# A change to a kernel

A Trainium2 kernel in Tile for eight cores. Each change is traced through the code before it is run; then its result is given, and at the end why.

## The inputs

From the reference program:

~~~python
kernel_name = 'mk_xattn_ffn_d2_seqx_r4_c03969'
~~~

The reference program's inputs, by name, type and shape, before any split over the cores:

~~~text
x: bfloat16 [64, 128, 256]
ctx_1024: bfloat16 [64, 128, 256]
L0_xattn_igate_w: bfloat16 [4, 768]
L0_xattn_igate_b: bfloat16 [4]
L0_xattn_fgate_w: bfloat16 [4, 768]
L0_xattn_fgate_b: bfloat16 [4]
L0_xattn_out_w: bfloat16 [256]
L0_ffn_weight: bfloat16 [256, 256]
L1_xattn_Wq: bfloat16 [256, 256]
L1_xattn_Wkv: bfloat16 [256, 512]
L1_ffn_w_gate: bfloat16 [1024, 256]
L1_ffn_w_up: bfloat16 [1024, 256]
L1_ffn_w_down: bfloat16 [256, 1024]
~~~

## The kernel

This version passes the check below. Lines that stand in the diff are not repeated here, as marked.

~~~python
import numpy as np
from concourse import mybir
from concourse.libnrt import get_dma_mask_from_physical, logical_to_physical_core_id
A = mybir.AluOpType
F = mybir.ActivationFunctionType
X = mybir.AxisListType
ET = mybir.EngineType
BF = mybir.dt.bfloat16
F32 = mybir.dt.float32
F16 = mybir.dt.float16
NB = 8
S = 128
E = 256
NH = 4
DH = 64
INNER = 1024
LN_EPS = 1e-5
NEG = -1.0e30
R16 = 1536.0
R8 = 192.0
def input_shard_spec():
    shard = (("core_a", "core_b", "hbm"), None, None)
    return {"x": shard, "ctx_1024": shard}
def _phys(arm, rank):
    base = arm.logical - arm.logical % 8
    return logical_to_physical_core_id(base + rank, arm.node_id_4, trn_type="TRN2")
def _mask(arm, src, dst):
    return get_dma_mask_from_physical(_phys(arm, src), _phys(arm, dst))
def kernel(tc, ins, outs):
    nc = tc.nc
    V, AC, PL, PE, SP = nc.vector, nc.scalar, nc.gpsimd, nc.tensor, nc.sync
    with tc.sbuf_pool(name="sb", bufs=1) as sb, tc.psum_pool(name="ps", bufs=1) as pp:
        def T(name, shape, dt=BF):
            return sb.tile(shape, dt, name=name)
        def R(tag, shape, dt=BF, bufs=2):
            return sb.tile(shape, dt, name=tag, tag=tag, bufs=bufs)
# ... lines 37 to 62 stand in the diff
        SP.dma_start(out=wq[:], in_=ins["L1_xattn_Wq"].rearrange("(k p) i -> p k i", p=128))
        wkv = T("wkv", [128, 2, 2 * E])
        SP.dma_start(out=wkv[:], in_=ins["L1_xattn_Wkv"].rearrange("(k p) i -> p k i", p=128))
        wo = T("wo", [128, E])
        SP.dma_start(out=wo[:], in_=ins["L0_xattn_out_w"][:].rearrange("(o e) -> o e", o=1).broadcast_to([128, E]))
        wg = T("wg", [128, 8, E])
        SP.dma_start(out=wg[:], in_=ins["L1_ffn_w_gate"].rearrange("(k p) i -> p k i", p=128))
        wu = T("wu", [128, 8, E])
# ... lines 71 to 85 stand in the diff
                         fill=NEG, base=0, channel_multiplier=-1)
        ind = T("ind", [64, 32])
        V.tensor_copy(ind[0:32], idb[0:32, 0:32])
# ... lines 89 to 170 stand in the diff
        V.tensor_copy(asp[0:32], al[:])
        V.tensor_tensor(asp[32:64], al[:], asp[0:32], A.subtract)
        msp = T("msp", [64, 128])
        V.tensor_copy(msp[0:32], mx[:])
# ... lines 175 to 239 stand in the diff
                for j in range(2):
# ... lines 241 to 258 stand in the diff
            for r in range(2):
                for i, b in enumerate(bs):
                    o2 = dd[:, r, i * 256:(i + 1) * 256]
                    PE.matmul(o2.rearrange("p (j s) -> p j s", j=2), lhsT=idb[:], rhs=cm[:].unsqueeze(1).broadcast_to([128, 2, 128]),
                              start=(i == 0), stop=False, skip_group_check=True)
                    for j in range(2):
                        row = 4 * b + 2 * j + r
                        o1 = dd[:, r, i * 256 + j * 128:i * 256 + (j + 1) * 128]
                        PE.matmul(o1, lhsT=asp[:], rhs=ind[:, row:row + 1].broadcast_to([64, 128]), start=False, stop=False, skip_group_check=True)
                        PE.matmul(o1, lhsT=indm[:, row:row + 1].broadcast_to([64, 128]), rhs=msp[:], start=False, stop=(i == 1 and j == 1), skip_group_check=True)
                        PE.matmul(qk[:, r, i * 256 + j * 128:i * 256 + (j + 1) * 128],
                                  lhsT=cT[64 * r:64 * r + 64, j, b], rhs=qT[64 * r:64 * r + 64, j, b],
                                  start=True, stop=True)
            de = R("r_de", [128, 2, 512])
            AC.activation(de[:], dd[:], F.Exp)
            cc_ = R("r_cc", [128, 2, 512])
            V.tensor_tensor(cc_[:], qk[:], de[:], A.mult)
            hp = mm2("hp")
            hv = hp[:, :, 0:NH * (DH + 1)].rearrange("p b (h d) -> p b h d", h=NH)
            for i, b in enumerate(bs):
                for h in range(NH):
                    j, r = h // 2, h % 2
                    PE.matmul(hv[:, i, h], lhsT=cc_[:, r, i * 256 + j * 128:i * 256 + (j + 1) * 128],
# ... lines 282 to 381 stand in the diff
                                  start=(k == 0), stop=(k == 1))
            sg = R("r_sg", [128, INNER])
            AC.activation(sg[:], gg[:].rearrange("p a b -> p (a b)"), F.Silu, scale=sgx[:, b:b + 1])
            p = R("r_p", [128, INNER])
            m1 = T(f"m1{b}", [128, 1], F32)
            V.tensor_tensor_reduce(p[:], sg[:], uu[:].rearrange("p a b -> p (a b)"), sux[:, b:b + 1], 1e-5,
                                   A.mult, A.max, accum_out=m1[:])
            jn = R("r_jn", [128, INNER])
            m2 = T(f"m2{b}", [128, 1], F32)
            V.tensor_scalar(jn[:], p[:], -1.0, m1[:], A.mult, A.max, accum_out=m2[:])
            qs = T(f"qp{b}", [128, 1], F32)
# ... lines 393 to 409 stand in the diff
        gat = T("gat", [128, 8, NB, E])
        ov = outs[0].rearrange("(c b) s e -> s c b e", c=8)
        with tc.collective(replica_groups=[list(range(8))], shared_outs=[gat[:]], sems=NB) as cc:
            for arm in tc.SwitchCoreId([ET.Pool, ET.SP], n=256):
                r = arm.logical % 8
                if r == 0:
                    cc.wait_entry_barrier(synchronizes=[gat[:]])
                    n = sum(bin(_mask(arm, i, 0)).count("1") for i in range(1, 8))
                    for b in range(NB):
                        cc.wait_inc(cc.sems[b], n, acquire=[gat[:, :, b]])
                        SP.dma_start(out=ov[:, 0, b], in_=ys[b][:])
                        SP.dma_start(out=ov[:, 1:8, b], in_=gat[:, 1:8, b])
                else:
                    for b in range(NB):
                        cc.remote_dma(gat[:, r, b], ys[b][:], remote_sem=cc.sems[b],
                                      pid=_phys(arm, 0) % 8, routing_id=arm.pa.rid,
                                      dma_engine_mask=_mask(arm, r, 0))
~~~

## The check

Each version is built for the chip and then run in the instruction-level simulator with its race detector on. The run must end, and the outputs must be finite and agree with the reference within bounds. A version can fail by a data race, a semaphore race, a deadlock, NaN or inf, wrong values, a read of memory that it has not written, or a refusal by the build. The simulator fills memory that was never written with NaN and refuses most reads of bytes that still belong to an earlier tile. Tile gives a tile its slot at its first write; tiles of one tag take their slots in the order in which the code first writes them, while other ready work may be reordered; a deadlock over slots is found when the kernel is built. The race detector takes semaphore waits and drains, with what follows from them, as order. Queue order serves between TensorE's matmuls and transposes, except in the row-tile case below; on another engine it does not order a compute instruction's write after an earlier compute instruction's read, whatever the distance. It also counts as data races, when nothing orders them, two engines on one PSUM bank and 32-partition quadrant, reads included; two matmuls from different row tiles of one tiling mode into one bank and quadrant; and two Pool instructions in which different Q7 cores both read or both write the same 16 partitions, the cores being counted from each operand's start partition. A wait on an engine's compute instruction covers its earlier compute instructions. Most reads of SBUF or PSUM bytes last written under another tensor's name are refused, padding included.

## Change 1, to the kernel above

~~~diff
--- before.py
+++ after.py
@@ -37,26 +37,24 @@
         def mm2(name="mm2", dt=F32):
             return pp.tile([128, 2, 512], dt, name=name, tag="mm2", bufs=3)
         def tp(name="tp", dt=BF):
-            return pp.tile([128, 8, 128], dt, name=name, tag="tp", bufs=1)
+            return pp.tile([128, 4, 128], dt, name=name, tag="b1", bufs=2)
         def sm(shape, name="sm", dt=F32):
-            return pp.tile(shape, dt, name=name, tag="sm", bufs=1)
+            return pp.tile(shape, dt, name=name, tag="b1", bufs=2)
         x = T("x", [128, NB, E])
         c = T("c", [128, NB, E])
         xr = ins["x"].rearrange("b s e -> s b e")
         cr = ins["ctx_1024"].rearrange("b s e -> s b e")
+        AC.dma_start(out=c[:, 0:4], in_=cr[:, 0:4])
+        SP.dma_start(out=x[:, 0:4], in_=xr[:, 0:4])
+        AC.dma_start(out=c[:, 4:8], in_=cr[:, 4:8])
+        SP.dma_start(out=x[:, 4:8], in_=xr[:, 4:8])
+        AC.preload_act_table_set("natural_log_exp_and_others")
         gw = T("gw", [8, 3 * E])
-        SP.dma_start(out=x[:, 0:4], in_=xr[:, 0:4])
-        AC.dma_start(out=c[:, 0:4], in_=cr[:, 0:4])
-        SP.dma_start(out=x[:, 4:8], in_=xr[:, 4:8])
-        AC.dma_start(out=c[:, 4:8], in_=cr[:, 4:8])
         SP.dma_start(out=gw[0:4], in_=ins["L0_xattn_igate_w"][:, :])
         SP.dma_start(out=gw[4:8], in_=ins["L0_xattn_fgate_w"][:, :])
-        gb = T("gb", [32, 2])
+        gb = T("gb", [1, 2, NH])
         for j, nm in enumerate(("L0_xattn_igate_b", "L0_xattn_fgate_b")):
-            for b in range(NB):
-                (SP if j else AC).dma_start(
-                    out=gb[4 * b:4 * b + 4, j:j + 1],
-                    in_=ins[nm][:].rearrange("(h o) -> h o", o=1))
+            SP.dma_start(out=gb[:, j], in_=ins[nm][:].rearrange("(o h) -> o h", o=1))
         wf = T("wf", [128, 2, E])
         SP.dma_start(out=wf[:], in_=ins["L0_ffn_weight"].rearrange("(k p) i -> p k i", p=128))
         wq = T("wq", [128, 2, E])
@@ -71,15 +69,14 @@
         SP.dma_start(out=wu[:], in_=ins["L1_ffn_w_up"].rearrange("(k p) i -> p k i", p=128))
         wd = T("wd", [128, 2, INNER])
         SP.dma_start(out=wd[:], in_=ins["L1_ffn_w_down"].rearrange("(k p) i -> p k i", p=128))
-        AC.preload_act_table_set("natural_log_exp_and_others")
         idb = T("idb", [128, 128])
-        V.memset(idb[:], 0.0)
+        PL.memset(idb[:], 0.0)
         PL.affine_select(idb[:], idb[:], pattern=[[-1, 128]], compare_op=A.not_equal,
                          fill=1.0, base=0, channel_multiplier=1)
+        id32 = T("id32", [128, 128], F32)
+        V.tensor_copy(id32[:], idb[:])
         idh = T("idh", [128, 128], F16)
         V.tensor_copy(idh[:], idb[:])
-        id32 = T("id32", [32, 32], F32)
-        V.tensor_copy(id32[:], idb[0:32, 0:32])
         cm = T("cm", [128, 128])
         V.memset(cm[:], 0.0)
         PL.affine_select(cm[:], cm[:], pattern=[[1, 128]], compare_op=A.is_ge,
@@ -89,82 +86,86 @@
         V.tensor_copy(ind[32:64], idb[32:64, 32:64])
         indm = T("indm", [64, 32])
         V.tensor_scalar(indm[:], ind[:], -1.0, None, A.mult)
+        cen = T("cen", [128, 128])
+        V.memset(cen[:], 0.0)
+        V.memset(cen[0:64, 0:64], -1.0 / DH)
+        V.memset(cen[64:128, 64:128], -1.0 / DH)
+        V.tensor_tensor(cen[:], cen[:], idb[:], A.add)
         ones32 = T("ones32", [128, 128], F32)
-        V.memset(ones32[:], 1.0)
-        mhalf = T("mhalf", [128, 32], F32)
-        V.memset(mhalf[:], -0.5)
-        gbf = T("gbf", [32, 2], F32)
-        V.tensor_copy(gbf[:], gb[:])
-        w1 = T("w1", [128, E])
-        V.tensor_scalar(w1[:], wo[:], 1.0, None, A.add)
-        def ln_stats(src, name, bs):
-            n = len(bs)
-            st = T(name + "_st", [128, n, 6], F32)
-            mv = T(name + "_mv", [128, n, 2], F32)
-            for i, b in enumerate(bs):
-                V.bn_stats(st[:, i], src[:, b])
-                V.bn_aggr(mv[:, i], st[:, i])
-            ve = T(name + "_ve", [128, n], F32)
-            rs = T(name + "_rs", [128, n], F32)
-            PL.tensor_scalar(ve[:], mv[:, :, 1], LN_EPS, None, A.add)
-            PL.tensor_tensor(rs[:], ve[:], mhalf[:, 0:n], A.pow)
-            return mv, rs
-        def transposes(dst, src, ident, evac):
-            n = src.shape[1]
+        PL.memset(ones32[:], 1.0)
+        oneb = T("oneb", [128, 128])
+        PL.memset(oneb[:], 1.0)
+        va = T("va", [128, NB, NH, DH + 1])
+        PL.memset(va[:, :, :, DH:DH + 1], 1.0)
+        wfa = T("wfa", [128, 2, E + 1])
+        PL.memset(wfa[:, :, E:E + 1], 1.0)
+        kTa = T("kTa", [128, 2, NB, S + 1])
+        PL.memset(kTa[:, :, :, S:S + 1], 1.0)
+        vv = T("vv", [128, NB, E + 1])
+        PL.memset(vv[:, :, E:E + 1], 1.0)
+        def rsqrt(dst, src, scale, bias):
+            AC.activation(dst, src, F.Ln, scale=scale, bias=bias)
+            AC.activation(dst, dst, F.Exp, scale=-0.5)
+        def transpose_in(src, ident):
             t = tp(dt=src.dtype)
             for k in range(2):
-                for b in range(n):
-                    PE.transpose(t[:, k * n + b], src[:, b, k * 128:(k + 1) * 128], ident[:])
-            evac(dst, t[:, 0:2 * n].rearrange("p (k b) s -> p k b s", k=2))
-        def v_copy(dst, src):
-            V.tensor_copy(dst, src)
+                for b in range(2):
+                    PE.transpose(t[:, k * 2 + b], src[:, b, k * 128:(k + 1) * 128], ident[:])
+            return t[:].rearrange("p (k b) s -> p k b s", k=2)
         def a_copy(dst, src):
             AC.activation(dst, src, F.Copy)
         q = T("q", [128, NB, E])
         qT = T("qT", [128, 2, NB, S])
         cT = T("cT", [128, 2, NB, S])
+        for g in range(4):
+            sl = slice(2 * g, 2 * g + 2)
+            a_copy(cT[:, :, sl], transpose_in(c[:, sl], idb))
         for g in range(2):
-            sl = slice(4 * g, 4 * g + 4)
-            mv, rs = ln_stats(x[:, sl], f"ln0{g}", range(4))
+            st = T(f"st{g}", [128, 4, 6], F32)
+            mv = T(f"mv{g}", [128, 4, 2], F32)
+            for i in range(4):
+                V.bn_stats(st[:, i], x[:, 4 * g + i])
+                V.bn_aggr(mv[:, i], st[:, i])
+            rs = T(f"rs{g}", [128, 4], F32)
+            rsqrt(rs[:], mv[:, :, 1], 1.0, LN_EPS)
             for i in range(4):
                 V.tensor_scalar(q[:, 4 * g + i], x[:, 4 * g + i], mv[:, i, 0:1], rs[:, i:i + 1],
                                 A.subtract, A.mult)
-            transposes(cT[:, :, sl], c[:, sl], idb, a_copy)
-            transposes(qT[:, :, sl], q[:, sl], idb, v_copy)
+            for h in range(2):
+                sl = slice(4 * g + 2 * h, 4 * g + 2 * h + 2)
+                V.tensor_copy(qT[:, :, sl], transpose_in(q[:, sl], idb))
         gt = sm([128, 6, 8], "gt", BF)
         for k in range(6):
             PE.transpose(gt[:, k], gw[:, k * 128:(k + 1) * 128], idb[0:8, 0:8])
         gts = T("gts", [128, 6, 8], F32)
-        AC.activation(gts[:], gt[:], F.Copy)
-        gpad = T("gpad", [128, 4, NB, 2, NB, NH])
-        V.memset(gpad[:], 0.0)
-        for k in range(4):
-            for b in range(NB):
-                dst = gpad[:, k, b, :, b]
-                if k < 2:
-                    PL.tensor_copy(dst, gts[:, k].rearrange("p (j h) -> p j h", j=2))
-                else:
-                    PL.tensor_tensor(dst, gts[:, k].rearrange("p (j h) -> p j h", j=2),
-                                     gts[:, k + 2].rearrange("p (j h) -> p j h", j=2), A.add)
-        gp = sm([64, 128], "gp")
-        first = True
+        V.tensor_copy(gts[:], gt[:])
+        gwt = T("gwt", [128, 4, 8])
+        V.tensor_copy(gwt[:, 0:2], gts[:, 0:2])
+        V.tensor_tensor(gwt[:, 2:4], gts[:, 2:4], gts[:, 4:6], A.add)
+        gps = sm([128, 2, NB, NH], "gps")
+        for j in range(2):
+            PE.matmul(gps[:, j], lhsT=oneb[0:1], rhs=gb[:, j].unsqueeze(1).broadcast_to([1, NB, NH]),
+                      start=(j == 0), stop=False, skip_group_check=True)
         for b in range(NB):
             for k in range(4):
                 src = cT[:, k - 2, b] if k >= 2 else qT[:, k, b]
-                PE.matmul(gp[:], lhsT=gpad[:, k, b].rearrange("p j r h -> p (j r h)"), rhs=src,
-                          start=first, stop=(b == NB - 1 and k == 3))
-                first = False
+                PE.matmul(gps[:, :, b], lhsT=src, rhs=gwt[:, k].rearrange("p (j h) -> p j h", j=2),
+                          start=False, stop=(b == NB - 1 and k == 3), skip_group_check=True)
+        gsb = T("gsb", [128, 64], F32)
+        V.tensor_copy(gsb[:], gps[:].rearrange("p j b h -> p (j b h)"))
+        gp = sm([64, 128], "gp")
+        PE.transpose(gp[:], gsb[:], id32[:])
         fab = T("fab", [32, 128], F32)
-        AC.activation(fab[:], gp[32:64], F.Abs, bias=gbf[:, 1:2])
+        AC.activation(fab[:], gp[32:64], F.Abs)
         AC.activation(fab[:], fab[:], F.Exp, scale=-1.0)
         AC.activation(fab[:], fab[:], F.Ln, bias=1.0)
         fmn = T("fmn", [32, 128], F32)
-        V.tensor_scalar(fmn[:], gp[32:64], gbf[:, 1:2], 0.0, A.add, A.min)
+        V.tensor_scalar(fmn[:], gp[32:64], 0.0, None, A.min)
         cs = T("cs", [32, 129], F32)
         V.memset(cs[:, 0:1], 0.0)
         V.tensor_tensor_scan(cs[:, 1:129], fmn[:], fab[:], 0.0, A.add, A.subtract)
         al = T("al", [32, 128], F32)
-        V.scalar_tensor_tensor(al[:], gp[0:32], gbf[:, 0:1], cs[:, 0:128], A.add, A.subtract)
+        V.tensor_tensor(al[:], gp[0:32], cs[:, 0:128], A.subtract)
         mx = T("mx", [32, 128], F32)
         V.tensor_tensor_scan(mx[:], al[:], al[:], -3.0e38, A.max, A.max)
         asp = T("asp", [64, 128])
@@ -175,65 +176,64 @@
         V.tensor_tensor(msp[32:64], mx[:], msp[0:32], A.subtract)
         en = T("en", [32, 128], F32)
         V.tensor_tensor(en[:], cs[:, 1:129], mx[:], A.add)
-        V.tensor_scalar(en[:], en[:], -1.0, 40.0, A.mult, A.min)
+        V.tensor_scalar(en[:], en[:], -1.0, 25.0, A.mult, A.min)
         AC.activation(en[:], en[:], F.Exp)
         ent = sm([128, 32], "ent")
-        PE.transpose(ent[:], en[:], id32[:])
+        PE.transpose(ent[:], en[:], id32[0:32, 0:32])
         e8 = T("e8", [128, 32], F32)
         AC.activation(e8[:], ent[:], F.Copy, scale=8.0, bias=8.0e-8)
-        va = T("va", [128, NB, NH, DH + 1])
-        V.memset(va[:], 1.0)
-        vs = T("vs", [128, NB * NH], F32)
-        V.tensor_reduce(vs[:], c[:].rearrange("p b (h d) -> p (b h) d", h=NH), axis=X.X, op=A.add)
-        PL.tensor_scalar(vs[:], vs[:], 1.0 / DH, None, A.mult)
-        PL.tensor_tensor(va[:].rearrange("p b h d -> p (b h) d")[:, :, 0:DH],
-                         c[:].rearrange("p b (h d) -> p (b h) d", h=NH),
-                         vs[:].unsqueeze(2).broadcast_to([128, NB * NH, DH]), A.subtract)
+        for h in range(2):
+            vp = mm2("vc")
+            vv4 = vp[:].rearrange("p i (b j d) -> p (i b) j d", b=2, j=2)
+            for b in range(4):
+                for j in range(2):
+                    PE.matmul(vv4[:, b, j], lhsT=cT[:, j, 4 * h + b], rhs=cen[:], start=True, stop=True)
+            a_copy(va[:, 4 * h:4 * h + 4, :, 0:DH],
+                   vp[:].rearrange("p i (b h d) -> p (i b) h d", b=2, h=NH))
         asum = T("asum", [128, 4], F32)
-        jk = T("jk", [128, 2048])
-        for j, w in enumerate((wf, wg, wu, wd)):
-            n = w.shape[1] * w.shape[2]
-            AC.activation(jk[:, 0:n], w[:].rearrange("p a b -> p (a b)"), F.Abs, accum_out=asum[:, j:j + 1])
-        tot = sm([128, 4], "tot")
-        PE.matmul(tot[:], lhsT=ones32[:], rhs=asum[:], start=True, stop=True)
         wsc = T("wsc", [128, 4], F32)
-        V.tensor_scalar(wsc[:, 0:1], tot[:, 0:1], 1.0 / (E * E), 1e-5, A.mult, A.max)
-        V.tensor_scalar(wsc[:, 1:4], tot[:, 1:4], 1.0 / (E * INNER), 1e-5, A.mult, A.max)
-        wsn = T("wsn", [128, 4], F32)
-        V.tensor_scalar(wsn[:], wsc[:], -1.0, None, A.mult)
         wiv = T("wiv", [128, 4], F32)
-        V.reciprocal(wiv[:], wsc[:])
-        wt = {}
-        for j, (nm, w) in enumerate((("f", wf), ("g", wg), ("u", wu), ("d", wd))):
-            n = w.shape[1] * w.shape[2]
-            wfl = w[:].rearrange("p a b -> p (a b)")
-            q0 = w[:].rearrange("p a b -> p (a b)")
-            PL.tensor_scalar(q0, wfl, wsc[:, j:j + 1], wsn[:, j:j + 1], A.min, A.max)
-            PL.tensor_scalar(q0, q0, wiv[:, j:j + 1], R8, A.mult, A.add)
-            a, bcols = w.shape[1], w.shape[2]
-            qv = q0.rearrange("p (a b) -> p a b", a=a)
-            o = T("wt" + nm, [128, bcols // 128, a, 128])
-            blocks = [(i, k) for i in range(bcols // 128) for k in range(a)]
-            for s0 in range(0, len(blocks), 8):
-                part = blocks[s0:s0 + 8]
-                t = tp()
-                for m, (i, k) in enumerate(part):
-                    PE.transpose(t[:, m], qv[:, k, i * 128:(i + 1) * 128], idb[:])
-                of = o[:].rearrange("p i a o -> p (i a) o")
-                AC.activation(of[:, s0:s0 + len(part)], t[:, 0:len(part)], F.Copy, bias=-R8)
-            wt[nm] = o
+        def scale_of(j0, ws):
+            for j, w in enumerate(ws):
+                n = w.shape[1] * w.shape[2]
+                jk = R("r_jk", [128, 2048], bufs=1)
+                AC.activation(jk[:, 0:n], w[:].rearrange("p a b -> p (a b)"), F.Abs,
+                              accum_out=asum[:, j0 + j:j0 + j + 1])
+            m = len(ws)
+            tot = sm([128, 4], "tot")
+            PE.matmul(tot[:, 0:m], lhsT=ones32[:], rhs=asum[:, j0:j0 + m], start=True, stop=True)
+            sl = slice(j0, j0 + m)
+            V.tensor_scalar(wsc[:, sl], tot[:, 0:m], 1.0 / (128 * n), 1e-5, A.mult, A.max)
+            V.reciprocal(wiv[:, sl], wsc[:, sl])
+        def ternary(w, j):
+            f = w[:].rearrange("p a b -> p (a b)")
+            V.tensor_scalar(f, f, wiv[:, j:j + 1], R8, A.mult, A.add)
+            V.tensor_scalar(f, f, R8 + 1.0, R8 - 1.0, A.min, A.max)
+        scale_of(0, (wf,))
+        ternary(wf, 0)
+        wfm = T("wfm", [128, 2], F32)
+        V.tensor_reduce(wfm[:], wf[:], axis=X.X, op=A.add)
+        V.tensor_scalar(wfm[:], wfm[:], -1.0 / E, None, A.mult)
+        for k in range(2):
+            V.tensor_scalar(wf[:, k], wf[:, k], wfm[:, k:k + 1], None, A.add)
+        t = transpose_in(wf[:], idb)
+        V.tensor_copy(wfa[:, :, 0:E].rearrange("p k (a o) -> p k a o", a=2), t)
         wqT = T("wqT", [128, 2, 2, 128])
-        transposes(wqT[:], wq[:], idb, v_copy)
+        V.tensor_copy(wqT[:], transpose_in(wq[:], idb))
         wkT = T("wkT", [128, 2, 2, 128])
-        transposes(wkT[:], wkv[:, :, 0:E], idb, v_copy)
-        gps = mm2("gps")
+        V.tensor_copy(wkT[:], transpose_in(wkv[:, :, 0:E], idb))
+        gq = mm2("gq")
+        g32 = T("g32", [128, 2, E], F32)
+        gsum = T("gsum", [128, 2], F32)
         gT = T("gT", [128, 2, E])
         for j in range(2):
             for k in range(2):
-                PE.matmul(gps[:, 0, j * E:(j + 1) * E], lhsT=wkT[:, k, j], rhs=wqT[:, k].rearrange("p a b -> p (a b)"),
+                PE.matmul(gq[:, j, 0:E], lhsT=wkT[:, k, j], rhs=wqT[:, k].rearrange("p a b -> p (a b)"),
                           start=(k == 0), stop=(k == 1))
-        AC.activation(gT[:], gps[:, 0].rearrange("p (j i) -> p j i", j=2), F.Copy, scale=1.0 / 16.0)
-        kT = T("kT", [128, 2, NB, S])
+            AC.activation(g32[:, j], gq[:, j, 0:E], F.Copy, scale=1.0 / 16.0, accum_out=gsum[:, j:j + 1])
+        V.tensor_scalar(gsum[:], gsum[:], -1.0 / E, None, A.mult)
+        for j in range(2):
+            V.tensor_scalar(gT[:, j], g32[:, j], gsum[:, j:j + 1], None, A.add)
         for i in range(2):
             kp = mm2("kp")
             for hf in range(2):
@@ -241,18 +241,24 @@
                     PE.matmul(kp[:, hf], lhsT=gT[:, j, i * 128:(i + 1) * 128],
                               rhs=cT[:, j, 4 * hf:4 * hf + 4].rearrange("p b s -> p (b s)"),
                               start=(j == 0), stop=(j == 1))
-            AC.activation(kT[:, i], kp[:].rearrange("p a (b s) -> p (a b) s", b=4), F.Copy)
-        vv = T("vv", [128, NB, E + 1])
-        V.memset(vv[:, :, E:E + 1], 1.0)
-        for h in range(4):
+            a_copy(kTa[:, i, :, 0:S], kp[:].rearrange("p a (b s) -> p (a b) s", b=4))
+        for h in range(2):
             vp = mm2("vp")
-            for i in range(2):
+            vpv = vp[:].rearrange("p i (b e) -> p (i b) e", b=2)
+            for i in range(4):
                 for j in range(2):
-                    PE.matmul(vp[:, i, 0:E], lhsT=cT[:, j, 2 * h + i], rhs=wkv[:, j, E:2 * E],
+                    PE.matmul(vpv[:, i], lhsT=cT[:, j, 4 * h + i], rhs=wkv[:, j, E:2 * E],
                               start=(j == 0), stop=(j == 1))
-            AC.activation(vv[:, 2 * h:2 * h + 2, 0:E], vp[:, :, 0:E], F.Copy)
+            a_copy(vv[:, 4 * h:4 * h + 4, 0:E], vpv)
+        w1 = T("w1", [128, E])
+        PL.tensor_scalar(w1[:], wo[:], 1.0, None, A.add)
         x1 = T("x1", [128, NB, E])
-        for pr in range(4):
+        x2 = T("x2", [128, NB, E])
+        x3 = T("x3", [128, NB, E], F32)
+        xqT = T("xqT", [128, 2, NB, S])
+        sgx = T("sgx", [128, NB], F32)
+        sux = T("sux", [128, NB], F32)
+        def mlstm(pr):
             bs = (2 * pr, 2 * pr + 1)
             dd = mm2("dd")
             qk = mm2("qk")
@@ -282,100 +288,140 @@
                               rhs=va[:, b, h], start=True, stop=True)
             sq = R("r_sq", [128, 2, NH, DH])
             AC.activation(sq[:], hv[:, :, :, 0:DH], F.Square)
-            sa = T(f"sa{pr}", [128, 8], F32)
-            AC.activation(sa[:].rearrange("p (b h) -> p b h", b=2), hv[:, :, :, DH], F.Abs)
+            sa = T(f"sa{pr}", [128, 2, NH], F32)
+            AC.activation(sa[:], hv[:, :, :, DH], F.Abs)
             ss = T(f"ss{pr}", [128, 8], F32)
             V.tensor_reduce(ss[:], sq[:].rearrange("p b h d -> p (b h) d"), axis=X.X, op=A.add)
             nn = T(f"nn{pr}", [128, 8], F32)
-            V.scalar_tensor_tensor(nn[:], sa[:], 8.0e-8, e8[:, 8 * pr:8 * pr + 8], A.add, A.max)
-            V.scalar_tensor_tensor(nn[:], nn[:], LN_EPS, nn[:], A.mult, A.mult)
-            V.scalar_tensor_tensor(nn[:], ss[:], 1.0 / DH, nn[:], A.mult, A.add)
-            hs = T(f"hs{pr}", [128, 8], F32)
-            PL.tensor_tensor(hs[:], nn[:], mhalf[:, 0:8], A.pow)
+            V.scalar_tensor_tensor(nn[:], sa[:].rearrange("p b h -> p (b h)"), 8.0e-8, e8[:, 8 * pr:8 * pr + 8], A.add, A.max)
+            V.scalar_tensor_tensor(nn[:], nn[:], LN_EPS * DH, nn[:], A.mult, A.mult)
+            V.tensor_tensor(nn[:], ss[:], nn[:], A.add)
+            hs = T(f"hs{pr}", [128, 2, NH], F32)
+            rsqrt(hs[:].rearrange("p b h -> p (b h)"), nn[:], 1.0 / DH, 0.0)
             t1 = R("r_t1", [128, 2, E])
-            for i in range(2):
-                V.tensor_tensor(t1[:, i].rearrange("p (h d) -> p h d", h=NH), hv[:, i, :, 0:DH],
-                                hs[:, 4 * i:4 * i + 4].unsqueeze(2).broadcast_to([128, NH, DH]), A.mult)
-            V.tensor_tensor(t1[:], t1[:], w1[:].unsqueeze(1).broadcast_to([128, 2, E]), A.mult)
-            V.tensor_tensor(x1[:, 2 * pr:2 * pr + 2], t1[:], x[:, 2 * pr:2 * pr + 2], A.add)
-        x2 = T("x2", [128, NB, E], F32)
-        x3 = T("x3", [128, NB, E], F32)
-        xq = T("xq", [128, NB, E], F16)
-        xqT = T("xqT", [128, 2, NB, S])
-        sgx = T("sgx", [128, NB], F32)
-        sux = T("sux", [128, NB], F32)
-        for g in range(2):
-            sl = slice(4 * g, 4 * g + 4)
-            mv, rs = ln_stats(x1[:, sl], f"ln1{g}", range(4))
-            n1 = T(f"n1{g}", [128, 4, E])
-            for i in range(4):
-                V.tensor_scalar(n1[:, i], x1[:, 4 * g + i], mv[:, i, 0:1], rs[:, i:i + 1], A.subtract, A.mult)
-            n1T = T(f"n1T{g}", [128, 2, 4, S])
-            transposes(n1T[:], n1[:], idb, a_copy)
+            V.tensor_tensor(t1[:].rearrange("p b (h d) -> p b h d", h=NH), hv[:, :, :, 0:DH],
+                            hs[:].unsqueeze(3).broadcast_to([128, 2, NH, DH]), A.mult)
+            PL.tensor_tensor(t1[:], t1[:], w1[:].unsqueeze(1).broadcast_to([128, 2, E]), A.mult)
+            PL.tensor_tensor(x1[:, 2 * pr:2 * pr + 2], t1[:], x[:, 2 * pr:2 * pr + 2], A.add)
+        def stats(name, sums):
+            n = sums.shape[1]
+            m = T(name + "_m", [128, n], F32)
+            z = T(name + "_z", [128, n], F32)
+            V.tensor_scalar(m[:], sums[:, :, 0], 1.0 / E, None, A.mult)
+            V.tensor_tensor(m[:], m[:], m[:], A.mult)
+            V.scalar_tensor_tensor(z[:], sums[:, :, 1], 1.0 / E, m[:], A.mult, A.subtract)
+            V.tensor_scalar(z[:], z[:], 0.0, None, A.max)
+            r = T(name + "_r", [128, n], F32)
+            rsqrt(r[:], z[:], 1.0, LN_EPS)
+            return r
+        def transposed(src, name):
+            t = transpose_in(src, idb)
+            xT = R(name, [128, 2, 2, S])
+            a_copy(xT[:], t)
+            sT = R(name + "q", [128, 2, 2, S])
+            AC.activation(sT[:], t, F.Square)
+            return xT, sT
+        def linear0(pr):
+            sl = slice(2 * pr, 2 * pr + 2)
+            xT, sT = transposed(x1[:, sl], "r_x1T")
             fo = mm2("fo")
-            fv = fo[:].rearrange("p a (b e) -> p (a b) e", b=2)
-            for i in range(4):
+            for i in range(2):
                 for k in range(2):
-                    PE.matmul(fv[:, i], lhsT=n1T[:, k, i], rhs=wt["f"][:, k].rearrange("p a o -> p (a o)"),
+                    PE.matmul(fo[:, i, 0:E + 1], lhsT=xT[:, k, i], rhs=wfa[:, k], start=(k == 0), stop=(k == 1))
+                for k in range(2):
+                    PE.matmul(fo[:, i, E + 1:E + 2], lhsT=sT[:, k, i], rhs=oneb[:, 0:1], start=(k == 0), stop=(k == 1))
+            r = stats(f"l0{pr}", fo[:, :, E:E + 2])
+            V.tensor_scalar(r[:], r[:], wsc[:, 0:1], None, A.mult)
+            for i in range(2):
+                V.scalar_tensor_tensor(x2[:, 2 * pr + i], fo[:, i, 0:E], r[:, i:i + 1], x1[:, 2 * pr + i], A.mult, A.add)
+        def attn1(pr):
+            sl = slice(2 * pr, 2 * pr + 2)
+            xT, sT = transposed(x2[:, sl], "r_x2T")
+            sc = sm([128, 2, 256], "sc")
+            for i in range(2):
+                for k in range(2):
+                    PE.matmul(sc[:, i, 0:S + 1], lhsT=xT[:, k, i], rhs=kTa[:, k, 2 * pr + i],
                               start=(k == 0), stop=(k == 1))
-            V.scalar_tensor_tensor(x2[:, sl].rearrange("p b e -> p (b e)"), fo[:].rearrange("p a b -> p (a b)"),
-                                   wsc[:, 0:1], x1[:, sl].rearrange("p b e -> p (b e)"), A.mult, A.add)
-            mv, rs = ln_stats(x2[:, sl], f"ln2{g}", range(4))
-            n2 = T(f"n2{g}", [128, 4, E])
-            for i in range(4):
-                V.tensor_scalar(n2[:, i], x2[:, 4 * g + i], mv[:, i, 0:1], rs[:, i:i + 1], A.subtract, A.mult)
-            n2T = T(f"n2T{g}", [128, 2, 4, S])
-            transposes(n2T[:], n2[:], idb, a_copy)
-            sc = mm2("sc")
-            for i in range(4):
                 for k in range(2):
-                    PE.matmul(sc[:, 0, i * 128:(i + 1) * 128], lhsT=n2T[:, k, i], rhs=kT[:, k, 4 * g + i],
-                              start=(k == 0), stop=(k == 1))
-            nm = T(f"nm{g}", [128, 4], F32)
-            V.tensor_reduce(nm[:], sc[:, 0].rearrange("p (b s) -> p b s", b=4), axis=X.X, op=A.max, negate=True)
-            pe_ = T(f"pe{g}", [128, 4, S])
-            for i in range(4):
-                AC.activation(pe_[:, i], sc[:, 0, i * 128:(i + 1) * 128], F.Exp, bias=nm[:, i:i + 1])
+                    PE.matmul(sc[:, i, S + 1:S + 2], lhsT=sT[:, k, i], rhs=oneb[:, 0:1], start=(k == 0), stop=(k == 1))
+            nm = T(f"nm{pr}", [128, 2], F32)
+            V.tensor_reduce(nm[:], sc[:, :, 0:S], axis=X.X, op=A.max, negate=True)
+            r = stats(f"l1{pr}", sc[:, :, S:S + 2])
+            V.tensor_tensor(nm[:], nm[:], r[:], A.mult)
+            pe_ = R("r_pe", [128, 2, S])
+            for i in range(2):
+                AC.activation(pe_[:, i], sc[:, i, 0:S], F.Exp, scale=r[:, i:i + 1], bias=nm[:, i:i + 1])
             pt = tp()
-            for i in range(4):
+            for i in range(2):
                 PE.transpose(pt[:, i], pe_[:, i], idb[:])
-            pT = T(f"pT{g}", [128, 4, S])
-            V.tensor_copy(pT[:], pt[:, 0:4])
-            for h in range(2):
-                av = mm2("av")
-                for i in range(2):
-                    PE.matmul(av[:, i, 0:E + 1], lhsT=pT[:, 2 * h + i], rhs=vv[:, 4 * g + 2 * h + i],
-                              start=True, stop=True)
-                rc = T(f"rc{g}{h}", [128, 2], F32)
-                V.reciprocal(rc[:], av[:, :, E])
-                for i in range(2):
-                    b = 4 * g + 2 * h + i
-                    V.scalar_tensor_tensor(x3[:, b], av[:, i, 0:E], rc[:, i:i + 1], x2[:, b], A.mult, A.add)
-            mv, rs = ln_stats(x3[:, sl], f"ln3{g}", range(4))
-            n3 = T(f"n3{g}", [128, 4, E], F32)
-            am = T(f"am{g}", [128, 4], F32)
-            for i in range(4):
-                PL.tensor_scalar(n3[:, i], x3[:, 4 * g + i], mv[:, i, 0:1], rs[:, i:i + 1], A.subtract, A.mult)
-            V.tensor_reduce(am[:], n3[:], axis=X.X, op=A.max, apply_absolute_value=True)
+            pT = R("r_pT1", [128, 2, S])
+            V.tensor_copy(pT[:], pt[:, 0:2])
+            av = mm2("av")
+            for i in range(2):
+                PE.matmul(av[:, i, 0:E + 1], lhsT=pT[:, i], rhs=vv[:, 2 * pr + i], start=True, stop=True)
+            rc = T(f"rc{pr}", [128, 2], F32)
+            V.reciprocal(rc[:], av[:, :, E])
+            sm3 = T(f"sm3{pr}", [128, 2], F32)
+            for i in range(2):
+                b = 2 * pr + i
+                V.scalar_tensor_tensor(x3[:, b], av[:, i, 0:E], rc[:, i:i + 1], x2[:, b], A.mult, A.add,
+                                       accum_out=sm3[:, i:i + 1])
+            V.tensor_scalar(sm3[:], sm3[:], -1.0 / E, None, A.mult)
+            xc = R("r_xc", [128, 2, E], F32)
+            sq3 = T(f"sq3{pr}", [128, 2], F32)
+            for i in range(2):
+                PL.tensor_scalar(xc[:, i], x3[:, 2 * pr + i], sm3[:, i:i + 1], None, A.add)
+                jk = R("r_jk3", [128, E])
+                AC.activation(jk[:], x3[:, 2 * pr + i], F.Square, bias=sm3[:, i:i + 1], accum_out=sq3[:, i:i + 1])
+            r3 = T(f"r3{pr}", [128, 2], F32)
+            rsqrt(r3[:], sq3[:], 1.0 / E, LN_EPS)
+            am = T(f"am{pr}", [128, 2], F32)
+            V.tensor_reduce(am[:], xc[:], axis=X.X, op=A.max, apply_absolute_value=True)
+            V.tensor_tensor(am[:], am[:], r3[:], A.mult)
             V.tensor_scalar(am[:], am[:], 1e-5, 1.0 / 127.0, A.max, A.mult)
-            qs = T(f"qs{g}", [128, 4], F32)
+            qs = T(f"qs{pr}", [128, 2], F32)
             V.reciprocal(qs[:], am[:])
-            for i in range(4):
-                V.tensor_scalar(xq[:, 4 * g + i], n3[:, i], qs[:, i:i + 1], R16, A.mult, A.add)
+            V.tensor_tensor(qs[:], qs[:], r3[:], A.mult)
+            xq = R("r_xq", [128, 2, E], F16)
+            for i in range(2):
+                PL.tensor_scalar(xq[:, i], xc[:, i], qs[:, i:i + 1], R16, A.mult, A.add)
             PL.tensor_scalar(sgx[:, sl], am[:], wsc[:, 1:2], None, A.mult)
             PL.tensor_scalar(sux[:, sl], am[:], wsc[:, 2:3], None, A.mult)
-            def evq(dst, src):
-                AC.activation(dst, src, F.Copy, bias=-R16)
-            transposes(xqT[:, :, sl], xq[:, sl], idh, evq)
+            AC.activation(xqT[:, :, sl], transpose_in(xq[:], idh), F.Copy, bias=-R16)
+        wt = {}
+        def big_weights():
+            scale_of(1, (wg, wu, wd))
+            for j, (nm, w) in enumerate((("g", wg), ("u", wu), ("d", wd)), 1):
+                ternary(w, j)
+                a, bcols = w.shape[1], w.shape[2]
+                o = T("wt" + nm, [128, bcols // 128, a, 128])
+                of = o[:].rearrange("p i a o -> p (i a) o")
+                blocks = [(i, k) for i in range(bcols // 128) for k in range(a)]
+                for s0 in range(0, len(blocks), 4):
+                    t = tp()
+                    for m, (i, k) in enumerate(blocks[s0:s0 + 4]):
+                        PE.transpose(t[:, m], w[:, k, i * 128:(i + 1) * 128], idb[:])
+                    AC.activation(of[:, s0:s0 + 4], t[:], F.Copy, bias=-R8)
+                wt[nm] = o[:].rearrange("p i a o -> p i (a o)")
+        mlstm(0)
+        mlstm(1)
+        linear0(0)
+        mlstm(2)
+        linear0(1)
+        attn1(0)
+        mlstm(3)
+        linear0(2)
+        attn1(1)
+        big_weights()
+        linear0(3)
+        attn1(2)
+        attn1(3)
         AC.preload_act_table(F.Silu)
         ys = []
-        wgv = wt["g"][:].rearrange("p i a o -> p i (a o)")
-        wuv = wt["u"][:].rearrange("p i a o -> p i (a o)")
-        wdv = wt["d"][:].rearrange("p i a o -> p i (a o)")
         for b in range(NB):
             gg = mm2("gg")
             uu = mm2("uu")
-            for dst, w in ((gg, wgv), (uu, wuv)):
+            for dst, w in ((gg, wt["g"]), (uu, wt["u"])):
                 for n in range(2):
                     for k in range(2):
                         PE.matmul(dst[:, n], lhsT=xqT[:, k, b], rhs=w[:, k, n * 512:(n + 1) * 512],
@@ -393,17 +439,19 @@
             V.tensor_scalar(m2[:], m2[:], 1.0 / 127.0, None, A.mult)
             V.reciprocal(qs[:], m2[:])
             yc = T(f"yc{b}", [128, 1], F32)
-            PL.tensor_scalar(yc[:], m2[:], wsc[:, 3:4], None, A.mult)
+            V.tensor_scalar(yc[:], m2[:], wsc[:, 3:4], None, A.mult)
             pq = R("r_pq", [128, INNER], F16)
-            V.tensor_scalar(pq[:], p[:], qs[:], R16, A.mult, A.add)
-            t = tp(dt=F16)
-            for k in range(8):
-                PE.transpose(t[:, k], pq[:, k * 128:(k + 1) * 128], idh[:])
             pT = R("r_pT", [128, 8, 128])
-            AC.activation(pT[:], t[:], F.Copy, bias=-R16)
+            for h in range(2):
+                sl = slice(h * 512, h * 512 + 512)
+                V.tensor_scalar(pq[:, sl], p[:, sl], qs[:], R16, A.mult, A.add)
+                t = tp(dt=F16)
+                for k in range(4):
+                    PE.transpose(t[:, k], pq[:, (4 * h + k) * 128:(4 * h + k + 1) * 128], idh[:])
+                AC.activation(pT[:, 4 * h:4 * h + 4], t[:], F.Copy, bias=-R16)
             yp = sm([128, E], "yp")
             for k in range(8):
-                PE.matmul(yp[:], lhsT=pT[:, k], rhs=wdv[:, k], start=(k == 0), stop=(k == 7))
+                PE.matmul(yp[:], lhsT=pT[:, k], rhs=wt["d"][:, k], start=(k == 0), stop=(k == 7))
             y = T(f"y{b}", [128, E])
             V.scalar_tensor_tensor(y[:], yp[:], yc[:], x3[:, b], A.mult, A.add)
             ys.append(y)
~~~

### Trace

Step 1. The diff, hunk by hunk.
- PSUM pools: `tp` shrinks to [128,4,128]; `tp` and `sm` share tag `b1`, bufs=2.
- Loads: `c` and `x` halves are reordered, the table preload moves up, and `gb` becomes [1,2,4] on one partition.
- Constants: `idb` is cleared on Pool, `id32` grows to [128,128], `cen`, `oneb` and ones columns in `wfa`, `kTa` are added, and the ones columns of `va`, `vv` are now written on Pool.
- `rsqrt` becomes Ln then Exp on ScalarE; `transpose_in` does four blocks at a time.
- Gates: `gps` [128,2,8,4] accumulates, then an fp32 transpose gives `gp`.
- `va` comes from `cT` times `cen`.
- Weights: `scale_of`, `ternary`, a centred `wf` and a centred `gT`.
- `mlstm`, `linear0`, `attn1` and `big_weights` become functions, called in an interleaved order.
- FFN: `pq` and `pT` are done in two halves, and `yc` moves to VectorE.

Step 2. PSUM space and `b1`. `mm2` holds 3 × 2 banks = 6 and `b1` holds 2 × 1 = 2, eight in all. The largest `sm` is `sc` [128,2,256] fp32, 2048 bytes, exactly one bank. Could two slots deadlock? In `attn1` the writes run: transposed x2, `sc`, `pt`, transposed xq. `pt` takes the first slot once both ScalarE copies have read it; the xq transpose takes `sc`'s slot after the Exps, which already precede `pt`. In the FFN the order is t, t, `yp`, and each t is emptied by its own activation. No release there depends on a later tile of the tag.

Step 3. Gate matmuls. `gps[:, j]` has `start=(j == 0)`: j=0 clears the bank's bits, j=1 overwrites its own 32 columns, and `start=False` from then on. At b=0, k=0 the columns `gps[:, :, 0]` have bits set, so the product is added to the bias; at b=7, k=3 `stop` is true. The Trainium skill's PSUM page gives this rule: without the first flag a matmul adds where the bit is set and overwrites where it is clear. `oneb[0:1]` against `gb` has K=1, both on the same row tile. `gsb` is ordered (j b h), so row j·32+4b+h of `gp` matches the former layout, with the bias already inside. The later `V.tensor_tensor(al[:], gp[0:32], cs[:, 0:128], A.subtract)` has one PSUM input, which is legal.

Step 4. `va`. `vv4[:, b, j]` is 128 columns of one bank; every matmul there has start and stop both true, so no sum is open to be broken. `cen` is identity minus 1/64 on each 64-block, giving c minus its head mean. The ones column at DH is written by the Pool memset. This part agrees with the old computation.

Step 5. `wf` path. 192 + w/scale rounds to integers in bf16, is clamped to 191..193, and is reduced in fp32 to 256·192 plus the ternary sum. Subtracting the mean leaves t − m. `n` in `scale_of(0, (wf,))` is 512, so 128·512 = 65536 = E·E. With three big weights the last n is 2048, and 128·2048 = E·INNER. The constants agree.

Step 6. `linear0`. `fo[:, i, 0:E + 1]` is a finished two-matmul group before `fo[:, i, E + 1:E + 2]` starts in the same bank; the second start clears bits and not data. `stats` then reads sum and sum of squares from columns 256 and 257, both written. `wsc[:, 0:1]` is used here, and `scale_of(0, ...)` wrote it.

Step 7. `mlstm` tail. `V.tensor_tensor(t1..., hv[:, :, :, 0:DH], hs...)` has three free dimensions; the DVE state page names three 3-D patterns for this form, so it fits. Clamping at 25 instead of 40 keeps the Ln input near 3e18. The Pool operations on `t1` and `x1` touch SBUF only.

Step 8. `attn1`, first half. The two groups per i in `sc` run one after another, and the second i starts after the first is complete. Scores are scaled by r inside Exp, with `nm` multiplied by the same positive r. `kTa` column S is the ones column, giving the sum of x2. `accum_out` on `scalar_tensor_tensor` with `A.add` last gives the row sum, and the variance then comes from the biased Square. Sound as arithmetic.

Step 9. `attn1`, end: `PL.tensor_scalar(sgx[:, sl], am[:], wsc[:, 1:2], None, A.mult)` and the same for `sux` with `wsc[:, 2:3]`. Who writes `wsc[:, 1:4]`? The writer is `V.tensor_scalar(wsc[:, sl], tot[:, 0:m], ...)` in `scale_of`, with `sl = slice(j0, j0 + m)`. The call `scale_of(0, (wf,))` has j0=0, m=1, so it covers column 0 only. The call with j0=1, m=3 is `scale_of(1, (wg, wu, wd))`, and it stands inside `big_weights`.

Step 10. The calls in order: `mlstm(0)`, `mlstm(1)`, `linear0(0)`, `mlstm(2)`, `linear0(1)`, `attn1(0)`, `mlstm(3)`, `linear0(2)`, `attn1(1)`, `big_weights()`, `linear0(3)`, `attn1(2)`, `attn1(3)`. So `attn1(0)` issues its reads of columns 1 and 2 with only column 0 written, and `attn1(1)` does the same. Could the scheduler put the later write first? Dependencies follow the traced order: at the read no write to those columns exists, so no read-after-write edge is drawn, and the later write to the same bytes becomes a write after the read, which must wait for it. The write therefore comes after on every schedule. Does anything else fill `wsc`? The tile has no memset in the diff; its declaration `wsc = T("wsc", [128, 4], F32)` is followed by `wiv` and the functions. The old code wrote columns 1:4 with a direct line before any use, and that line is removed. Nothing closes this.

Step 11. What follows. `sgx[:, 0:4]` and `sux[:, 0:4]` are products with unwritten words, which the simulator holds as NaN. `sgx` feeds the Silu `scale=sgx[:, b:b + 1]` and `sux` the `V.tensor_tensor_reduce` for b=0..3, so NaN would also reach those outputs if the read itself were let through. `attn1(2)` and `attn1(3)` read real values.

Step 12. Remaining places. `wt` is filled before the FFN. `pq` halves are written before their transposes, and `pT` is complete before `yp`. `rsqrt` passes `LN_EPS` as a float bias; the ScalarE page allows an immediate. `yc` on VectorE reads `wsc[:, 3:4]` after `big_weights`, so it is written by then.

Step 13. Weighing. The fault of steps 9 and 10 is certain on every schedule: Pool reads `wsc` columns 1 and 2 in `attn1(0)` before any instruction has written them. NaN in the output is its consequence, and is the second choice of letter. No earlier build refusal or race was found. The forecast is a failure by a read of never-written memory.

Verdict before the run: it reads memory that it has not written, or goes out of bounds (chance of passing: 4 in 100).

### Result

The version read memory that it had not written, or went out of bounds.

~~~text
concourse.bass_interp.WorkerFailure: Worker process crashed during simulation: 1 (exit code 1), 2 (exit code 1), 3 (exit code 1), 4 (exit code 1), 5 (exit code 1), 6 (exit code 1), 7 (exit code 1), 8 (exit code 1)
Worker 1 raised RuntimeError: Attempt to read data for sbuf tensor wsc_347 (id: 52) accessed memory that's uninitialized
(The other workers' errors are in this exception's `raised`, and on stderr.)
~~~

## Trying a fix

Steps 9 and 10 found it: the message's `wsc_347` is tile `wsc`, whose columns 1 and 2 `attn1(0)` reads too early. `scale_of(1, (wg, wu, wd))` has to precede that call; moving it alone keeps `ternary` and the transposes in `big_weights` late, and covers `attn1(1)` too.

~~~diff
--- before.py
+++ after.py
@@ -391,5 +391,4 @@
         wt = {}
         def big_weights():
-            scale_of(1, (wg, wu, wd))
             for j, (nm, w) in enumerate((("g", wg), ("u", wu), ("d", wd)), 1):
                 ternary(w, j)
@@ -409,4 +408,5 @@
         mlstm(2)
         linear0(1)
+        scale_of(1, (wg, wu, wd))
         attn1(0)
         mlstm(3)
~~~

Columns 1 to 3 of `wsc` and `wiv` are now written before every `attn1` call, and the sums still read the weights before `ternary` rewrites them. `tot` takes a `b1` slot between finished users, so neither PSUM space nor slot order changes for the worse. The build already passed once; what remains is a numerical or later simulator fault, hidden by the early stop. Chance of passing: 87 in 100.

The patched version passed the check.

The run confirms that writing columns 1 to 3 of `wsc` before `attn1(0)` is enough for the check; it was not run on a chip. The patch cures the fault. It gives up part of the deferral: the three big weights' absolute sums now come ahead of `attn1(0)`. The `sgx` and `sux` products could instead follow `big_weights()`, since the `am` tiles have their own names per pair; that variant was not run.

## Why change 1 failed

The deciding rule is the check's: bytes must be written before they are read. Tile draws dependencies from earlier accesses, so a write traced after a read can only wait for it. Before the change, `V.tensor_scalar(wsc[:, 1:4], tot[:, 1:4], ...)` stood ahead of every attention block.

The code settles that a chip would be harmed as well (not run): `sgx` and `sux` for batches 0 to 3 would be scaled by whatever SBUF held.

The trace in hindsight. The forecast was right. Steps 9 and 10 decided it: they matched the columns that each `scale_of` call covers with the order of the calls, and step 10 ruled out a rescue by reordering. The passing run of the patched version settles, for the simulator, the doubts on PSUM slots, the gate sums and the deferred LayerNorm. Step 11's spread of NaN was not run, since the read was refused first.

To carry over. When work on a tile written in column slices is moved into functions called in a new order, list which call writes each column and check that it comes before the first call that reads it. In Tile a read traced before its write gets no dependency on that write.
